# A change to a kernel

A Trainium2 kernel in raw Bass for eight cores. Each change is traced through the code before it is run; then its result is given, and at the end why.

## The inputs

From the reference program:

~~~python
kernel_name = 'mk_xattn_seq_d2_seqx_r8_2a8e5c'
~~~

The reference program's inputs, by name, type and shape, before any split over the cores:

~~~text
x: float32 [128, 64, 128]
ctx_768: float32 [128, 64, 96]
mask_BxS2_if1: int32 [128, 64]
L0_xattn_wq1: float32 [1024, 128]
L0_xattn_wk1: float32 [1024, 128]
L0_xattn_wv1: float32 [1024, 128]
L0_xattn_wo1: float32 [128, 1024]
L0_xattn_bo1: float32 [128]
L0_xattn_wq2: float32 [1024, 128]
L0_xattn_wk2: float32 [1024, 96]
L0_xattn_wv2: float32 [1024, 96]
L0_xattn_wo2: float32 [128, 1024]
L0_xattn_bo2: float32 [128]
L0_xattn_w_geglu: float32 [1024, 128]
L0_xattn_b_geglu: float32 [1024]
L0_xattn_w_ffout: float32 [128, 512]
L0_xattn_b_ffout: float32 [128]
L0_xattn_ln1_g: float32 [128]
L0_xattn_ln1_b: float32 [128]
L0_xattn_ln2_g: float32 [128]
L0_xattn_ln2_b: float32 [128]
L0_xattn_ln3_g: float32 [128]
L0_xattn_ln3_b: float32 [128]
L1_xattn_Wq: float32 [128, 1024]
L1_xattn_Wk: float32 [96, 1024]
L1_xattn_Wv: float32 [96, 1024]
L1_xattn_Wo: float32 [1024, 128]
L1_xattn_gamma: float32 [128]
L1_xattn_beta: float32 [128]
~~~

## The kernel

This version passes the check below. Parts that the changes do not touch are left out, as marked.

~~~python
from contextlib import ExitStack
import numpy as np
import concourse.bass as bass
from concourse import mybir
from concourse.alu_op_type import AluOpType as ALU
F32 = mybir.dt.float32
F32R = mybir.dt.float32r
I32 = mybir.dt.int32
ACT = mybir.ActivationFunctionType
AX_X = mybir.AxisListType.X
NCORES = 8
P = 128
ALL_NB, SEQ, D = 128, 64, 128
NB = ALL_NB // NCORES
CD = 96
BPG = 4
TOK = BPG * SEQ
TPG = TOK // P
NG = NB // BPG
ROWS = NB * SEQ
TILES = ROWS // P
# ... lines 22 to 27 left out
HALF = 512
class Attn:
    def __init__(self, name, first, heads, kw, ctx, scale):
        self.name, self.first, self.heads, self.kw, self.ctx, self.scale = name, first, heads, kw, ctx, scale
        self.narrow = heads == 16
        self.fills = ([0, 1, 2, 3], [4, 5, 6, 7]) if self.narrow else ([0, 1], [2, 3])
        self.wide = heads * SEQ
SELF = Attn("self", 0, 16, D, False, 64 ** -0.5)
CROSS = Attn("cross", NG, 16, CD, True, 64 ** -0.5)
LAST = Attn("last", 2 * NG, 8, CD, True, 128 ** -0.5)
STEPS = range(-2, LAST.first + NG + 2)
NARROW_UNITS = 2 * LAST.first
UNITS = 2 * (LAST.first + NG)
def attn(v):
    for a in (SELF, CROSS, LAST):
        if a.first <= v < a.first + NG:
            return a
    return None
def group(v):
    return v - attn(v).first
def unit_attn(u):
    return attn(u // 2) if 0 <= u < UNITS else None
def narrow(u):
    return 0 <= u < NARROW_UNITS
def scored(v, s):
    if s % 2 or not attn(v):
        return []
    if not attn(v + 1):
        return [2 * v, 2 * v + 1] if s == 0 else []
    return [2 * v + s // 2]
def scores_total(u):
    return 4 * min(u + 1, NARROW_UNITS) + 2 * max(u + 1 - NARROW_UNITS, 0)
def pv_total(u):
    return 4 * (u + 1)
FFN_NORM, END_NORM = 2 * NG, 3 * NG
def norm_slots(m):
# ... lines 64 to 78 stand in the diff
    return f if 0 <= f < NG else None
def fills(v, p):
    return [("query", v + 1, k) for k in attn(v + 1).fills[p]] if attn(v + 1) else []
def turns(u):
# ... lines 83 to 98 stand in the diff
    if f is not None:
        ffn = [("up", f, 0), ("up", f, 1)] if p == 1 else [("ffn_head", f)]
    if late(v):
        uses = q[0:1] + ffn + q[1:2] if p == 1 else val + ffn + q
    else:
        uses = q[2:3] + val[0:1] + ffn + q[3:4] + val[1:2]
# ... lines 105 to 111 left out
NORMED = {}
SPLIT_USES = ("head", "ffn_head", "fold_qk", "fold_last")
BANKS = 4
RING = {}
HIGHS = {}
for _v in STEPS:
    for _s in range(4):
        for _u in second_half(_v, _s) if _s % 2 else first_half(_v, _s):
            RING[_u] = len(RING)
            if _u[0] == "ffn_head" or _u[0] == "head" and attn(_u[1]) is not LAST:
# ... lines 122 to 135 stand in the diff
def matmul3(pe, out, w, v):
    (w_hi, w_lo), (v_hi, v_lo) = w, v
    pe.matmul(out, w_lo, v_hi, start=True, stop=False)
    pe.matmul(out, w_hi, v_lo, start=False, stop=False)
    return pe.matmul(out, w_hi, v_hi, start=False, stop=True)
def wait(eng, sem, value):
    if value > 0:
        eng.wait_ge(sem, value)
VECS = ("L1_xattn_gamma", "L1_xattn_beta", "L0_xattn_bo1", "L0_xattn_bo2", "L0_xattn_b_ffout")
NORM_COLS = ("ln1_g", "ln1_b", "ln2_g", "ln2_b", "ln3_g", "ln3_b")
def build(nc, t, out):
    with ExitStack() as stack:
        def sb(name, shape, dt=F32):
            return stack.enter_context(nc.sbuf_tensor(name, shape, dt))
        def sem(name):
            return stack.enter_context(nc.semaphore(name))
        def hi_lo(name, shape):
            return [sb(f"{name}_{n}", shape, F32R) for n in ("hi", "lo")]
        ps_s = stack.enter_context(nc.psum_tensor("ps_s", [P, 2 * HALF], F32))
        ps_o = stack.enter_context(nc.psum_tensor("ps_o", [P, 2 * HALF], F32))
# ... lines 156 to 164 left out
        xrow = sb("xrow", [P, 2, TPG, D])
# ... lines 166 to 172 left out
        moments = sb("moments", [P, TPG, 2])
        rstd = sb("rstd", [P, TPG])
        varp = sb("varp", [P, TPG])
        eps = sb("eps", [P, TPG])
        carrier = sb("carrier", [P, 1])
        mhalf = sb("mhalf", [P, TPG])
        any_key = sb("any_key", [P, TILES])
        last_eps = sb("last_eps", [P, TILES])
        row_eps = sb("row_eps", [P, TILES])
# ... lines 182 to 186 left out
        orow = sb("orow", [P, 2, TPG, D])
        w_split = {a.name: hi_lo(f"w_{a.name}", [P, 24, P]) for a in (SELF, CROSS)}
        wo_t = {a.name: sb(f"wo_{a.name}", [P, 8, D]) for a in (SELF, CROSS)}
        fold_qk = hi_lo("fold_qk", [P, LAST.heads, CD])
        wg_t = [w[:, 0:8, :] for w in w_split["self"]]
# ... lines 192 to 198 stand in the diff
        def views(buf, *parts):
            found, at = [], 0
            for rows, k, n in parts:
                found.append(buf[0:rows, at:at + k * n].rearrange("p (k n) -> p k n", k=k))
                at += k * n
            return found
        raw_self = raw_a[:, :].rearrange("p (k n) -> p k n", k=24)
# ... lines 206 to 208 left out
        def normed(use):
            if use[0] == "ffn_head":
                return FFN_NORM + use[1]
            return None if attn(use[1]) is LAST else use[1]
        def scale_shift(m):
            at = 2 * (m // NG)
            return norm_cols[:, at:at + 1], norm_cols[:, at + 1:at + 2]
        def out_bias(m):
# ... lines 217 to 224 stand in the diff
        ident_ready, const_ready, mask_step = sem("ident_ready"), sem("const_ready"), sem("mask_step")
        ones_ready = sem("ones_ready")
        self_high, self_low = sem("self_high"), sem("self_low")
        split_high, split_low = sem("split_high"), sem("split_low")
        ring_done, ring_high = sem("ring_done"), sem("ring_high")
        ring_free = [sem(f"ring_free{i}") for i in range(BANKS)]
        scores_done, max_done, shifted, exp_done = sem("scores_done"), sem("max_done"), sem("shifted"), sem("exp_done")
        sum_done, recip_done, prob_ready = sem("sum_done"), sem("recip_done"), sem("prob_ready")
        pv_done, ot_copied = sem("pv_done"), sem("ot_copied")
        half_added, resid_done = sem("half_added"), sem("resid_done")
        stat, var_ready, scaled_ready, rstd_ready = sem("stat"), sem("var_ready"), sem("scaled_ready"), sem("rstd_ready")
        centred, rows_ready, biased = sem("centred"), sem("rows_ready"), sem("biased")
        def ring_bank(use):
            return ps_ring[RING[use] % BANKS]
        def ring_release(use):
            return ring_free[RING[use] % BANKS]
        def ring_filled(eng, use):
            eng.wait_ge(ring_done, RING[use] + 1)
        def ring_empty(eng, use):
            wait(eng, ring_release(use), RING[use] // BANKS)
        def ring_read(eng, uses):
            for bank in range(BANKS):
                found = [RING[u] // BANKS for u in uses if RING[u] % BANKS == bank]
                if found:
                    eng.wait_ge(ring_free[bank], max(found) + 1)
        def tokens(v, batch, n):
            return slice(group(v) * TOK + batch * SEQ, group(v) * TOK + (batch + n) * SEQ)
        def rows_of(g):
            return x[:, g * TPG:(g + 1) * TPG, :]
        def flat(rows):
            return rows.rearrange("p t d -> p (t d)")
        def split_job(job):
            name, c = job
            if name == "ctx":
                part = slice(512 * c, 512 * c + 512)
                return kt[0:CD, part], ct[0][0:CD, part], ct[1][0:CD, part]
            if name == "wg":
                return (w[:, 4 * c:4 * c + 4, :] for w in (wg_raw, *wg_t))
# ... lines 263 to 271 stand in the diff
            if kind == "fold_qk":
                ps = bank[:, 0:4 * CD].rearrange("p (k r) -> p k r", k=4)
                mm = [(ps[:, k, :], wq_last[:, 4 * c + k, :], wk_last[:, 4 * c + k, :]) for k in range(4)]
                return ps, mm, [w[:, 4 * c:4 * c + 4, :] for w in fold_qk]
            ps = bank[0:CD, :].rearrange("p (k r) -> p k r", k=4)
            mm = [(ps[:, k, :], wv_last[:, 4 * c + k, :], wo_last[:, 4 * c + k, :]) for k in range(4)]
            return ps, mm, [w[0:CD, 4 * c:4 * c + 4, :] for w in fold_vo]
        def head_parts(use):
            ps = ring_bank(use)[:, 0:TOK]
# ... lines 281 to 286 left out
        def _(sp):
            xr = t["x"].rearrange("b s d -> (b s) d").rearrange("(t p) d -> p t d", p=P)
            orows = out.rearrange("b s d -> (b s) d").rearrange("(t p) d -> p t d", p=P)
# ... lines 290 to 302 stand in the diff
            sp.wait_ge(scores_done, scores_total(0))
            sp.dma_start(kt[0:CD, :], t["ctx"]).then_inc(ctx_loaded, 16)
            for name, at, rows in (("wq2", 0, P), ("wk2", 8, CD), ("wv2", 16, CD)):
                sp.dma_start(raw_cross[0:rows, at:at + 8, :], chunks(name)).then_inc(cross_loaded, 16)
            sp.wait_ge(scores_done, scores_total(2))
            sp.dma_start(wo_t["cross"][:, :, :], chunks("wo2")).then_inc(wo_loaded, 16)
            for e in range(2):
                sp.dma_start(mask_h[64 * e:64 * e + 64, :, :],
                             t["mask"].rearrange("(t e) s -> e t s", e=2)[e:e + 1].to_broadcast([64, TILES, SEQ]))\
                    .then_inc(mask_loaded, 16)
            sp.dma_start(mask_i, t["mask"].rearrange("(a b) s -> a (b s)", a=1)).then_inc(mask_loaded, 16)
# ... lines 314 to 330 stand in the diff
            for _ in range(WARM_UP):
                pe.matmul(ps_o[:, 0:P], ident[:, :], ident[:, :], start=True, stop=True)
            def head(use):
# ... lines 334 to 341 left out
                if m is not None:
                    pe.wait_ge(rows_ready, m + 1)
                for k in range(TPG):
# ... lines 345 to 355 stand in the diff
                for o, w, v in fold_parts(use)[1]:
                    last = pe.matmul(o, w, v, start=True, stop=True)
                last.then_inc(ring_done, 1)
# ... lines 359 to 365 stand in the diff
                for j in range(2):
                    c = 2 * i + j + (FC if kind == "gate" else 0)
                    last = matmul3(pe, ring_bank(use)[:, j * TOK:(j + 1) * TOK], [w[:, c, :] for w in wg_t],
# ... lines 369 to 380 left out
                last.then_inc(ring_done, 1)
            def queries(use):
                _, v, k = use
# ... lines 384 to 392 stand in the diff
                    ring_read(pe, LAST_FOLDS)
                rows = [f[:, v % 2, :] for f in xt]
                keys = [f[0:CD, tokens(v, 0, BPG)] for f in ct] if a.ctx else rows
# ... lines 396 to 402 stand in the diff
                last.then_inc(ring_done, 1)
            def scores(u):
                v, p = divmod(u, 2)
                a, par = attn(v), v % 2
                if p == 0:
                    ring_read(pe, [k for b in range(2) for k in fills(v - 1, b)])
                if narrow(u):
                    wait(pe, shifted, u)
                    for m in range(4):
                        for e in range(2):
                            for c in range(2):
                                for r in range(2):
                                    part, at = slice(64 * r, 64 * r + 64), (2 * p + e) * SEQ
                                    mm = pe.matmul(ps_s[64 * c:64 * c + 64, r * HALF + (2 * m + e) * SEQ:r * HALF + (2 * m + e + 1) * SEQ],
                                                   qk[part, par, 2 * m + c, at:at + SEQ],
                                                   qk[part, par, 2 * m + c, TOK + at:TOK + at + SEQ], start=True, stop=True)
                                    if (m, e) == (3, 1):
                                        mm.then_inc(scores_done, 1)
                    return
                wait(pe, shifted, max(u - 1, NARROW_UNITS))
                if p == 0:
                    pe.wait_ge(mask_step, MASK_STEPS)
                    pe.wait_ge(ones_ready, min(group(v), 1) + 1)
                for m in range(4):
                    for e in range(2):
                        for c in range(2):
                            b, h, at = 2 * p + e, 2 * m + c, p * HALF + (2 * m + e) * SEQ
                            mm = pe.matmul(ps_s[64 * c:64 * c + 64, at:at + SEQ], yt[0:a.kw + 1, par, b, h * SEQ:(h + 1) * SEQ],
                                           kt[0:a.kw + 1, tokens(v, b, 1)], start=True, stop=True)
                            if (m, e) == (3, 1):
                                mm.then_inc(scores_done, 1)
            def turn(use):
                _, u, h = use
                pe.wait_ge(prob_ready, u + 1)
                ring_empty(pe, use)
                for m in range(4):
                    at = h * HALF + m * P
                    last = pe.transpose(ring_bank(use)[:, m * P:(m + 1) * P], prob[:, u % 2, at:at + P], ident[:, :])
                last.then_inc(ring_done, 1)
            def values(use):
                _, u, h = use
# ... lines 444 to 450 stand in the diff
                if a.ctx:
                    keys = [f[0:CD, tokens(v, 2 * p, 2)] for f in ct]
                else:
# ... lines 454 to 457 left out
            def heads_out(u):
# ... lines 459 to 461 left out
                if narrow(u):
                    wait(pe, ot_copied, u)
                    for j in range(8):
                        for e in range(2):
                            for r in range(2):
                                part, h, at = slice(64 * e, 64 * e + 64), 2 * j + r, r * HALF + j * SEQ
                                mm = pe.matmul(ps_o[64 * r:64 * r + 64, e * HALF + j * SEQ:e * HALF + (j + 1) * SEQ],
                                               vt[part, u % 2, h * 64:(h + 1) * 64], pt[part, u % 2, at:at + SEQ],
                                               start=True, stop=True)
                                if j == 7:
                                    mm.then_inc(pv_done, 1)
                    return
                pe.wait_ge(ot_copied, NARROW_UNITS)
                if p == 0:
                    wait(pe, resid_done, group(v))
                for m in range(4):
                    for e in range(2):
                        for c in range(2):
                            part, h, at = slice(64 * e, 64 * e + 64), 2 * m + c, (2 * m + c) * SEQ
                            mm = pe.matmul(ps_o[64 * c:64 * c + 64, e * HALF + p * D:e * HALF + (p + 1) * D],
                                           pt[part, u % 2, at:at + SEQ], vt[part, u % 2, h * D:(h + 1) * D],
                                           start=(m == 0), stop=(m == 3))
                            if m == 3:
                                mm.then_inc(pv_done, 1)
            def project(use):
                u = use[1]
                a = unit_attn(u)
                if u in (2 * SELF.first, 2 * CROSS.first):
                    pe.wait_ge(wo_loaded, 16 if a is SELF else 32)
# ... lines 491 to 495 left out
            for v in STEPS:
                f = ffn_group(v)
                for s in range(4):
                    p, u = s // 2, 2 * v + s // 2
                    q, ffn = fills(v, p), p == 1 and f is not None
                    if s % 2 == 0:
# ... lines 502 to 506 left out
                        if late(v):
                            if p == 0 and attn(v + 1) is LAST:
                                head(("head", v + 1))
                            if p == 1:
                                for use in value_uses(u):
                                    values(use)
# ... lines 513 to 520 stand in the diff
                    if late(v):
                        if p == 0:
                            for use in value_uses(u):
# ... lines 524 to 555 left out
        def queries_out(eng, copy, use):
# ... lines 557 to 559 left out
            if a.narrow:
                copy(qk[:, par, k, :], ring_bank(use)[:, :]).then_inc(ring_release(use), 1)
            else:
                copy(yt[0:a.kw, par, :, 2 * k * SEQ:(2 * k + 2) * SEQ].rearrange("p b (h i) -> p b h i", h=2),
                     ring_bank(use)[0:a.kw, :].rearrange("p (h b i) -> p b h i", h=2, b=BPG)).then_inc(ring_release(use), 1)
        def turn_out(eng, copy, use):
            _, u, h = use
            ring_filled(eng, use)
            if u >= 2:
                eng.wait_ge(pv_done, pv_total(u - 2))
            copy(pt[:, u % 2, h * HALF:(h + 1) * HALF], ring_bank(use)[:, :]).then_inc(ring_release(use), 1)
        def values_out(eng, copy, use):
            _, u, h = use
            ring_filled(eng, use)
            if u >= 2:
                eng.wait_ge(pv_done, pv_total(u - 2))
            copy(vt[:, u % 2, h * HALF:(h + 1) * HALF], ring_bank(use)[:, :]).then_inc(ring_release(use), 1)
        @block.scalar
        def _(act):
            def copy(dst, src):
# ... lines 580 to 605 stand in the diff
                a = unit_attn(u)
                act.wait_ge(shifted, u + 1)
                p = prob[:, u % 2, 0:a.wide]
                act.activation(p, p, ACT.Exp, scale=a.scale).then_inc(exp_done, 1)
            def heads_copied(u):
                act.wait_ge(pv_done, pv_total(u))
                if u > 0:
                    ring_filled(act, ("proj", u - 1))
                copy(ot[:, :, :].rearrange("p j (e q) -> p e j q", e=2),
                     ps_o[:, :].rearrange("p (e j q) -> p e j q", e=2, j=8)).then_inc(ot_copied, 1)
            split_self(0)
            split_self(1)
            for v in STEPS:
# ... lines 619 to 624 stand in the diff
                        if use[0] == "query" and on_act(use):
                            queries_out(act, copy, use)
                        elif use[0] == "turn" and on_act(use):
                            turn_out(act, copy, use)
                        elif use[0] == "value":
                            values_out(act, copy, use)
                        elif use[0] == "gate":
# ... lines 632 to 640 stand in the diff
                        split_self(4)
                        split_self(5)
                    if (v, s) in SPLITS:
# ... lines 644 to 648 left out
                        raw, hi, _ = split_job(job)
                        copy(hi, raw).then_inc(split_high, 1)
        @block.vector
        def _(dve):
            def copy(dst, src):
                return dve.tensor_copy(dst, src)
            def low(use):
                ps, (hi, lo) = head_parts(use) if "head" in use[0] else fold_parts(use)[::2]
                m = normed(use) if "head" in use[0] else None
                if m is None:
                    dve.wait_ge(ring_high, HIGHS[use] + 1)
                    dve.tensor_tensor(lo, ps, hi, ALU.subtract).then_inc(ring_release(use), 1)
                    return
                if m == 0:
# ... lines 663 to 674 stand in the diff
                    dve.wait_ge(x_second, 16)
                elif m == 2:
                    dve.wait_ge(x_rest, 16)
                elif m >= END_NORM:
# ... lines 679 to 711 stand in the diff
                u = use[1]
                ring_filled(dve, use)
# ... lines 714 to 734 stand in the diff
                ring_read(dve, [("gate", f, i)])
                ring_filled(dve, use)
                if i == 0 and f > 0:
                    ring_filled(dve, ("down", f - 1))
                for j in range(2):
                    c = 2 * i + j
                    ins = dve.scalar_tensor_tensor(out=hidden[:, c, :], in0=ring_bank(use)[:, j * TOK:(j + 1) * TOK],
                                                   scalar=cols[:, c:c + 1], in1=gate_t[:, c, :], op0=ALU.add, op1=ALU.mult)
                ins.then_inc(ring_release(use), 1)
            def add_down(use):
                f = use[1]
                ring_filled(dve, use)
                dve.wait_ge(biased, FFN_NORM + f + 1)
                xs = flat(rows_of(f))
                dve.tensor_tensor(xs, ring_bank(use)[:, 0:TOK], xs, ALU.add).then_inc(ring_release(use), 1)
            def split_self(n):
                raw, hi, lo = self_split(n)
                dve.wait_ge(self_high, n + 1)
                dve.tensor_tensor(lo, raw, hi, ALU.subtract).then_inc(self_low, 1)
            def mask_rows():
                dve.wait_ge(mask_loaded, 48)
                dve.wait_ge(ctx_loaded, 16)
                dve.tensor_scalar(kt[CD:CD + 1, :], mask_i, 0.0, MASKED, ALU.is_equal, ALU.mult).then_inc(mask_step, 1)
# ... lines 758 to 761 left out
                dve.tensor_scalar(last_eps[:], any_key[:], 0.0, -3e38, ALU.is_equal, ALU.mult).then_inc(mask_step, 1)
                dve.wait_ge(mask_step, 4)
                dve.tensor_scalar(row_eps[:], last_eps[:], 10.0, None, ALU.mult).then_inc(mask_step, 1)
                dve.wait_ge(mask_step, 5)
                dve.tensor_tensor(last_eps[:], row_eps[:], row_eps[:], ALU.subtract).then_inc(mask_step, 1)
                dve.wait_ge(mask_step, 6)
                dve.tensor_scalar(row_eps[:], last_eps[:], EPS, None, ALU.add).then_inc(mask_step, 1)
# ... lines 769 to 781 stand in the diff
                dve.tensor_tensor(p, ps, top.unsqueeze(2).to_broadcast([P, a.heads, SEQ]), ALU.subtract).then_inc(shifted, 1)
            def sums(u):
                p, _, total = heads_of(u, prob)
                dve.wait_ge(exp_done, u + 1)
                dve.tensor_reduce(total, p, AX_X, ALU.add).then_inc(sum_done, 1)
                dve.wait_ge(sum_done, u + 1)
                dve.reciprocal(total, total).then_inc(recip_done, 1)
            dve.memset(mhalf[:], -0.5).then_inc(const_ready, 1)
            dve.memset(eps[:], EPS).then_inc(const_ready, 1)
            for v in STEPS:
                f = ffn_group(v)
                for s in range(4):
                    stats_of, rows_for = STATS_AT.get((v, s)), ROWS_AT.get((v, s))
# ... lines 795 to 811 stand in the diff
                            for w in scored(v, s - 1):
                                sums(w)
# ... lines 814 to 826 left out
                        if stats_of in FFN_NORMS:
                            norm_stats(stats_of)
                        if ffn:
# ... lines 830 to 841 stand in the diff
                        split_self(4)
                        split_self(5)
# ... lines 844 to 846 left out
        def _(pool):
# ... lines 848 to 851 left out
            pool.wait_ge(const_ready, 2)
            def root(m):
# ... lines 854 to 864 stand in the diff
                pool.wait_ge(rows_ready, m + 1)
                xs = rows_of(norm_group(m))
                pool.tensor_tensor(xs, xs, out_bias(m).unsqueeze(1).to_broadcast([P, TPG, D]), ALU.add).then_inc(biased, 1)
            def weigh(u):
# ... lines 869 to 871 left out
                pool.tensor_tensor(p, p, ssum[:, u % 2, 0:a.heads].unsqueeze(2).to_broadcast([P, a.heads, SEQ]),
                                   ALU.mult).then_inc(prob_ready, 1)
            for v in STEPS:
                for s in range(4):
                    if s % 2:
                        for w in scored(v, s - 1):
# ... lines 878 to 883 stand in the diff
                        raw, hi, lo = split_job(SPLITS[(v, s)])
                        pool.wait_ge(split_high, SPLIT_AT[SPLITS[(v, s)]] + 1)
                        pool.tensor_tensor(lo, raw, hi, ALU.subtract).then_inc(split_low, 1)
                    if (v, s) in ONES_AT:
                        k = ONES_AT[(v, s)]
                        pool.wait_ge(scores_done, scores_total(2 * (LAST.first - 2 + k) + 1))
                        pool.wait_ge(biased, v + 3)
                        pool.memset(yt[CD:CD + 1, k, :, 0:LAST.heads * SEQ], 1.0).then_inc(ones_ready, 1)
                        pool.wait_ge(ones_ready, k + 1)
def kernel(**inputs):
    import concourse.bacc as bacc
    from concourse.bass_utils import run_bass_kernel_spmd
    def whole(name):
        return np.asarray(inputs[name])
    def rows_in_chunks(w):
        return w.reshape(-1, P, w.shape[1]).transpose(1, 0, 2).reshape(P, -1)
# ... lines 900 to 906 stand in the diff
        "w_geglu": l0("w_geglu").T, "w_ffout": rows_in_chunks(l0("w_ffout").T), "b_geglu": l0("b_geglu").reshape(-1, P).T,
        "norm_cols": np.stack([l0(n) for n in NORM_COLS], axis=1),
        "vecs": np.broadcast_to(np.concatenate([whole(n) for n in VECS])[None], (P, len(VECS) * D)),
# ... lines 910 to 921 left out
~~~

## The check

Each version is built for the chip and then run in the instruction-level simulator with its race detector on. The run must end, and the outputs must be finite and agree with the reference within bounds. A version can fail by a data race, a semaphore race, a deadlock, NaN or inf, wrong values, a read of memory that it has not written, or a refusal by the build. The simulator fills memory that was never written with NaN and refuses most reads of bytes that still belong to an earlier tile.

## Change 1, to the kernel above

~~~diff
--- before.py
+++ after.py
@@ -64,15 +64,21 @@
     if m < FFN_NORM:
         return (m - 2, 0), (m - 2, 1)
     ready = m - FFN_NORM + CROSS.first + 1 if m < END_NORM else m - END_NORM + LAST.first + 1
-    return (ready, 3), (ready + 1, 0)
-NORMS = range(END_NORM + NG)
+    return (ready, 3), (ready + 1, 0 if m < END_NORM else 1)
+NORMS = range(END_NORM + NG - 1)
+TAIL_NORMS = range(END_NORM + NG - 1, END_NORM + NG + 1)
+LAST_STEP = LAST.first + NG - 1
 FFN_NORMS = range(FFN_NORM, END_NORM)
 STATS_AT = {norm_slots(m)[0]: m for m in NORMS}
 ROWS_AT = {norm_slots(m)[1]: m for m in NORMS}
 ONES_AT = {(LAST.first - 1, 2): 0, (LAST.first, 2): 1}
 BIAS_AT = {(0, 0): 0, (0, 1): 1} | {(m - 2, 2): m for m in range(2, END_NORM)}
 def norm_group(m):
-    return m % NG
+    return NG - 1 if m in TAIL_NORMS else m % NG
+def norm_tiles(m):
+    return range(m - TAIL_NORMS[0], m - TAIL_NORMS[0] + 1) if m in TAIL_NORMS else range(TPG)
+def stats_total(m):
+    return sum(len(norm_tiles(k)) + 1 for k in range(m)) + len(norm_tiles(m))
 FOLDS = {(4, 0): [("fold_qk", 0), ("fold_qk", 1)], (5, 0): [("fold_last", 0), ("fold_last", 1)]}
 def ffn_group(v):
     f = v - CROSS.first - 2
@@ -83,16 +89,20 @@
     return [("turn", u, h) for h in range(2 if narrow(u) else 1)] if unit_attn(u) else []
 def late(v):
     return attn(v + 1) is LAST or attn(v) is LAST
+def turned(v, s):
+    u = 2 * v + s // 2
+    return [u - 1] + ([u] if (v, s) == (LAST_STEP, 2) else []) if u < UNITS else []
 def value_uses(u):
     return [("value", u, h) for h in range(2)] if unit_attn(u) else []
 def first_half(v, s):
     p, u, f = s // 2, 2 * v + s // 2, ffn_group(v)
+    turn = [use for w in turned(v, s) for use in turns(w)]
     uses = [("gate", f, 0), ("gate", f, 1)] if p == 1 and f is not None else []
     if late(v):
         if p == 0 and attn(v + 1) is LAST:
             uses.append(("head", v + 1))
-        return uses + (value_uses(u) if p == 1 else []) + turns(u - 1)
-    return uses + fills(v, p)[0:2] + turns(u - 1) + FOLDS.get((v, s), [])
+        return uses + (value_uses(u) if p == 1 else []) + turn
+    return uses + fills(v, p)[0:2] + turn + FOLDS.get((v, s), [])
 def second_half(v, s):
     p, u, f = s // 2, 2 * v + s // 2, ffn_group(v)
     q, val, ffn = fills(v, p), value_uses(u), []
@@ -122,14 +132,16 @@
                 NORMED[_u] = len(NORMED)
             if _u[0] in SPLIT_USES:
                 HIGHS[_u] = len(HIGHS)
-SELF_SPLITS = [("q", 0), ("k", 0), ("q", 1), ("k", 1), ("v", 0), ("v", 1)]
+SELF_SPLITS, QK_SPLITS = 6, 4
 SPLITS = {(0, 3): ("ctx", 0), (1, 0): ("ctx", 1), (1, 1): ("q", 0), (1, 2): ("k", 0), (1, 3): ("q", 1), (2, 0): ("k", 1),
           (2, 1): ("v", 0), (2, 3): ("v", 1), (3, 1): ("wg", 0), (3, 2): ("wg", 1)}
 SPLIT_AT = {job: n for n, job in enumerate(SPLITS.values())}
 PART = {"q": 0, "k": 8, "v": 16}
 def on_act(use):
     if use[0] == "query":
-        return use[2] % 2 == 0 or (attn(use[1]).narrow and use[1] > 0)
+        if attn(use[1]) is LAST:
+            return use[2] == 0 or use[2] == 2 and ffn_group(use[1] - 1) is None
+        return use[2] % 2 == 0 or use[1] > 0
     if use[0] == "turn":
         return not narrow(use[1]) or use[2] == 0
     return use[0] == "value"
@@ -192,7 +204,6 @@
         fold_vo = [w[:, 8:16, :] for w in w_split["self"]]
         wf_t = sb("wf_t", [P, FC, P])
         norm_cols = sb("norm_cols", [P, len(NORM_COLS)])
-        turned = sb("turned", [P, TOK])
         vecs = sb("vecs", [P, len(VECS), D])
         cols = sb("cols", [P, 2 * FC])
         raw_a, raw_b = sb("raw_a", [P, 24 * P]), sb("raw_b", [P, 24 * P])
@@ -217,8 +228,8 @@
             return vecs[:, 2 + m // NG, :]
         x_first, x_second, x_rest = sem("x_first"), sem("x_second"), sem("x_rest")
         cols_loaded, vecs_loaded, mask_loaded, ctx_loaded = sem("cols_loaded"), sem("vecs_loaded"), sem("mask_loaded"), sem("ctx_loaded")
-        low_done = sem("low_done")
-        self_loaded = [sem(f"self_loaded{i}") for i in range(3)]
+        scaled = sem("scaled")
+        self_loaded = [sem(f"self_loaded{i}") for i in range(QK_SPLITS + 1)]
         wo_loaded, cross_loaded = sem("wo_loaded"), sem("cross_loaded")
         last_loaded, ffn_loaded = sem("last_loaded"), sem("ffn_loaded")
         out_sent = [sem("out_sent0"), sem("out_sent1")]
@@ -263,9 +274,7 @@
             at, rows = PART[name] + 4 * c, P if name == "q" else CD
             return (w[0:rows, at:at + 4, :] for w in (raw_cross, *w_split["cross"]))
         def self_split(n):
-            name, c = SELF_SPLITS[n]
-            at = PART[name] + 4 * c
-            return (w[:, at:at + 4, :] for w in (raw_self, *w_split["self"]))
+            return (w[:, 4 * n:4 * n + 4, :] for w in (raw_self, *w_split["self"]))
         def fold_parts(use):
             kind, c = use
             bank = ring_bank(use)
@@ -290,13 +299,13 @@
             def chunks(name, c=0, n=8):
                 return t[name].rearrange("p (k n) -> p k n", k=8)[:, c:c + n, :]
             sp.dma_start(rows_of(0), xr[:, 0:TPG, :]).then_inc(x_first, 16)
-            for c in range(2):
-                for name, at in (("wq1", 0), ("wk1", 8)):
-                    sp.dma_start(raw_self[:, at + 4 * c:at + 4 * c + 4, :], chunks(name, 4 * c, 4)).then_inc(self_loaded[c], 16)
-                if c == 0:
+            for n in range(QK_SPLITS):
+                at = slice(4 * n, 4 * n + 4)
+                sp.dma_start(raw_self[:, at, :], t["wqk1"].rearrange("p (k n) -> p k n", k=16)[:, at, :]).then_inc(self_loaded[n], 16)
+                if n == 0:
                     sp.dma_start(norm_cols[:, :], t["norm_cols"]).then_inc(cols_loaded, 16)
             sp.dma_start(rows_of(1), xr[:, TPG:2 * TPG, :]).then_inc(x_second, 16)
-            sp.dma_start(raw_self[:, 16:24, :], chunks("wv1")).then_inc(self_loaded[2], 16)
+            sp.dma_start(raw_self[:, 16:24, :], chunks("wv1")).then_inc(self_loaded[QK_SPLITS], 16)
             sp.dma_start(x[:, 2 * TPG:TILES, :], xr[:, 2 * TPG:TILES, :]).then_inc(x_rest, 16)
             sp.dma_start(flat(vecs[:]), t["vecs"]).then_inc(vecs_loaded, 16)
             sp.dma_start(wo_t["self"][:, :, :], chunks("wo1")).then_inc(wo_loaded, 16)
@@ -314,17 +323,19 @@
             sp.dma_start(cols[:, :], t["b_geglu"]).then_inc(ffn_loaded, 16)
             sp.dma_start(wf_t[:, :, :], t["w_ffout"].rearrange("p (k n) -> p k n", k=FC)).then_inc(ffn_loaded, 16)
             sp.wait_ge(scores_done, scores_total(4))
-            sp.wait_ge(self_low, len(SELF_SPLITS))
+            sp.wait_ge(self_low, SELF_SPLITS)
             for dst, name in ((wq_last, "wq3"), (wk_last, "wk3"), (wv_last, "wv3")):
                 sp.dma_start(dst, chunks(name)).then_inc(last_loaded, 16)
             sp.wait_ge(split_low, SPLIT_AT[("v", 1)] + 1)
             for dst, name in ((wg_raw, "w_geglu"), (wo_last, "wo3")):
                 sp.dma_start(dst, chunks(name)).then_inc(last_loaded, 16)
-            for g in range(NG):
-                sp.wait_ge(rows_ready, END_NORM + g + 1)
-                sp.dma_start(orows[:, g * TPG:(g + 1) * TPG, :], orow[:, g % 2, :, :]).then_inc(out_sent[g % 2], 16)
+            for m in (*NORMS[END_NORM:], *TAIL_NORMS):
+                g, tiles = norm_group(m), norm_tiles(m)
+                sp.wait_ge(rows_ready, m + 1)
+                sp.dma_start(orows[:, g * TPG + tiles[0]:g * TPG + tiles[-1] + 1, :], orow[:, g % 2, tiles[0]:tiles[-1] + 1, :])\
+                    .then_inc(out_sent[g % 2], 16)
             for p in range(2):
-                sp.wait_ge(out_sent[p], 16 * (NG // 2))
+                sp.wait_ge(out_sent[p], 16 * (NG // 2 + p))
         @block.tensor
         def _(pe):
             pe.wait_ge(ident_ready, 2)
@@ -345,11 +356,6 @@
                     src = xrow[:, m % 2, k, :] if m is not None else x[:, group(use[1]) * TPG + k, :]
                     last = pe.transpose(ring_bank(use)[:, k * P:(k + 1) * P], src, ident[:, :])
                 last.then_inc(ring_done, 1)
-            def head_split(use):
-                if normed(use) is None:
-                    ring_read(pe, [use])
-                else:
-                    pe.wait_ge(low_done, NORMED[use] + 1)
             def fold(use):
                 pe.wait_ge(last_loaded, 16 * 5)
                 ring_empty(pe, use)
@@ -359,7 +365,7 @@
             def gate_or_up(use):
                 kind, f, i = use
                 if kind == "gate":
-                    head_split(("ffn_head", f))
+                    ring_read(pe, [("ffn_head", f)])
                     if f == 0:
                         pe.wait_ge(split_low, SPLIT_AT[("wg", 1)] + 1)
                 ring_empty(pe, use)
@@ -384,9 +390,9 @@
                 a = attn(v)
                 ring_empty(pe, use)
                 if k == 0:
-                    head_split(("head", v))
-                if v == SELF.first and k in (0, 4):
-                    pe.wait_ge(self_low, 2 if k == 0 else 4)
+                    ring_read(pe, [("head", v)])
+                if v == SELF.first and k % 2 == 0:
+                    pe.wait_ge(self_low, k // 2 + 1)
                 if v == CROSS.first and k == 0:
                     pe.wait_ge(split_low, SPLIT_AT[("k", 1)] + 1)
                 if v == LAST.first and k == 0:
@@ -396,7 +402,7 @@
                 for j in range(2):
                     if a.narrow:
                         of, width = (keys, a.kw) if j else (rows, P)
-                        w, tall = [w[0:width, 8 * j + k, :] for w in w_split[a.name]], P
+                        w, tall = [w[0:width, 2 * k + j if a is SELF else 8 * j + k, :] for w in w_split[a.name]], P
                     else:
                         of, w, tall = rows, [w[:, 2 * k + j, :] for w in fold_qk], a.kw
                     last = matmul3(pe, ring_bank(use)[0:tall, j * TOK:(j + 1) * TOK], w, of)
@@ -444,7 +450,7 @@
                 v, p = divmod(u, 2)
                 a = attn(v)
                 if u == 2 * SELF.first and h == 0:
-                    pe.wait_ge(self_low, len(SELF_SPLITS))
+                    pe.wait_ge(self_low, SELF_SPLITS)
                 if u == 2 * CROSS.first and h == 0:
                     pe.wait_ge(split_low, SPLIT_AT[("v", 1)] + 1)
                 ring_empty(pe, use)
@@ -513,8 +519,9 @@
                         else:
                             for use in q[0:2]:
                                 queries(use)
-                        for use in turns(u - 1):
-                            turn(use)
+                        for w in turned(v, s):
+                            for use in turns(w):
+                                turn(use)
                         for use in FOLDS.get((v, s), []):
                             fold(use)
                         continue
@@ -580,26 +587,25 @@
                 return act.activation(dst, src, ACT.Copy)
             def high(use):
                 ps, (hi, _) = head_parts(use) if "head" in use[0] else fold_parts(use)[::2]
-                if "head" in use[0] and normed(use) is not None:
-                    ring_read(act, [use])
-                    copy(hi, turned[:]).then_inc(ring_high, 1)
-                    return
-                ring_filled(act, use)
+                if use in NORMED:
+                    act.wait_ge(scaled, NORMED[use] + 1)
+                else:
+                    ring_filled(act, use)
                 copy(hi, ps).then_inc(ring_high, 1)
             def gates(use):
                 _, f, i = use
+                ring_filled(act, use)
                 if i == 0 and f == 0:
                     act.wait_ge(ffn_loaded, 32)
                 if i == 0 and f > 0:
                     ring_read(act, [("up", f - 1, 0), ("up", f - 1, 1)])
-                ring_filled(act, use)
                 for j in range(2):
                     c = 2 * i + j
                     ins = act.activation(gate_t[:, c, :], ring_bank(use)[:, j * TOK:(j + 1) * TOK], ACT.Gelu,
                                          bias=cols[:, FC + c:FC + c + 1])
                 ins.then_inc(ring_release(use), 1)
             def split_self(n):
-                act.wait_ge(self_loaded[n // 2], 32 if n < 4 else 16)
+                act.wait_ge(self_loaded[min(n, QK_SPLITS)], 16)
                 raw, hi, _ = self_split(n)
                 copy(hi, raw).then_inc(self_high, 1)
             def exps(u):
@@ -619,6 +625,7 @@
                 f = ffn_group(v)
                 for s in range(4):
                     u = 2 * v + s // 2
+                    gated = s >= 2 and f is not None and not late(v)
                     if s % 2 == 0 and narrow(u - 2):
                         heads_copied(u - 2)
                     for use in second_half(v, s) if s % 2 else first_half(v, s):
@@ -632,9 +639,12 @@
                             gates(use)
                         elif use[0] in SPLIT_USES:
                             high(use)
-                    for w in scored(v, s):
-                        exps(w)
-                    if (v, s) == (-1, 0):
+                        if use == ("value", u, 0) and gated and s == 3:
+                            exps(u)
+                    if not gated:
+                        for w in scored(v, s):
+                            exps(w)
+                    if (v, s) == (-2, 3):
                         split_self(2)
                         split_self(3)
                     if (v, s) == (-1, 1):
@@ -663,12 +673,11 @@
                     dve.wait_ge(cols_loaded, 16)
                 ring_filled(dve, use)
                 scale, shift = scale_shift(m)
-                dve.tensor_scalar(turned[:], ps, scale, shift, ALU.mult, ALU.add).then_inc(ring_release(use), 1)
-                dve.wait_ge(ring_release(use), RING[use] // BANKS + 1)
+                dve.tensor_scalar(ps, ps, scale, shift, ALU.mult, ALU.add).then_inc(scaled, 1)
                 dve.wait_ge(ring_high, HIGHS[use] + 1)
-                dve.tensor_tensor(lo, turned[:], hi, ALU.subtract).then_inc(low_done, 1)
+                dve.tensor_tensor(lo, ps, hi, ALU.subtract).then_inc(ring_release(use), 1)
             def norm_stats(m):
-                rows = rows_of(norm_group(m)) if m < END_NORM else orow[:, m % 2, :, :]
+                rows = rows_of(norm_group(m)) if m < END_NORM else orow[:, norm_group(m) % 2, :, :]
                 if m == 0:
                     dve.wait_ge(x_first, 16)
                 elif m == 1:
@@ -679,33 +688,35 @@
                     dve.wait_ge(resid_done, m - END_NORM + 1)
                 elif m >= NG:
                     ring_read(dve, [("proj", 2 * (m - NG)), ("proj", 2 * (m - NG) + 1)])
-                for k in range(TPG):
+                for k in norm_tiles(m):
                     dve.bn_stats(stats[:, k, :], rows[:, k, :]).then_inc(stat, 1)
-                dve.wait_ge(stat, (TPG + 1) * m + TPG)
+                dve.wait_ge(stat, stats_total(m))
                 dve.memset(carrier[:], 0.0).then_inc(stat, 1)
-                for k in range(TPG):
+                for k in norm_tiles(m):
                     ins = dve.bn_aggr(moments[:, k, :], stats[:, k, :])
                 ins.then_inc(var_ready, 1)
             def norm_rows(m):
-                src = rows_of(norm_group(m)) if m < END_NORM else orow[:, m % 2, :, :]
-                dst = xrow[:, m % 2, :, :] if m < END_NORM else src
-                if 2 <= m < END_NORM:
+                src, dst = rows_of(norm_group(m)), xrow[:, m % 2, :, :]
+                if m >= 2:
                     ring_filled(dve, ("head", m - 2) if m - 2 < FFN_NORM else ("ffn_head", m - 2 - FFN_NORM))
                 dve.wait_ge(var_ready, m + 1)
-                if m < END_NORM:
-                    dve.wait_ge(rstd_ready, m + 1)
-                    for k in range(TPG):
-                        ins = dve.tensor_scalar(dst[:, k, :], src[:, k, :], moments[:, k, 0:1], rstd[:, k:k + 1], ALU.subtract, ALU.mult)
-                    ins.then_inc(rows_ready, 1)
-                    return
+                dve.wait_ge(rstd_ready, m + 1)
                 for k in range(TPG):
-                    ins = dve.scalar_tensor_tensor(out=dst[:, k, :], in0=src[:, k, :], scalar=moments[:, k, 0:1], in1=vecs[:, 0, :],
+                    ins = dve.tensor_scalar(dst[:, k, :], src[:, k, :], moments[:, k, 0:1], rstd[:, k:k + 1], ALU.subtract, ALU.mult)
+                ins.then_inc(rows_ready, 1)
+            def centre(m):
+                rows = orow[:, norm_group(m) % 2, :, :]
+                dve.wait_ge(var_ready, m + 1)
+                for k in norm_tiles(m):
+                    ins = dve.scalar_tensor_tensor(out=rows[:, k, :], in0=rows[:, k, :], scalar=moments[:, k, 0:1], in1=vecs[:, 0, :],
                                                    op0=ALU.subtract, op1=ALU.mult)
                 ins.then_inc(centred, 1)
+            def scale_out(m):
+                rows = orow[:, norm_group(m) % 2, :, :]
                 dve.wait_ge(centred, m - END_NORM + 1)
                 dve.wait_ge(rstd_ready, m + 1)
-                for k in range(TPG):
-                    ins = dve.scalar_tensor_tensor(out=dst[:, k, :], in0=dst[:, k, :], scalar=rstd[:, k:k + 1], in1=vecs[:, 1, :],
+                for k in norm_tiles(m):
+                    ins = dve.scalar_tensor_tensor(out=rows[:, k, :], in0=rows[:, k, :], scalar=rstd[:, k:k + 1], in1=vecs[:, 1, :],
                                                    op0=ALU.mult, op1=ALU.add)
                 ins.then_inc(rows_ready, 1)
             def residual(use):
@@ -714,21 +725,22 @@
                 dve.wait_ge(biased, u // 2 + 1)
                 xs = x[:, 2 * group(u // 2) + u % 2, :]
                 dve.tensor_tensor(xs, ring_bank(use)[:, 0:D], xs, ALU.add).then_inc(ring_release(use), 1)
-            def last_residual(v):
-                g = group(v)
-                dve.wait_ge(pv_done, pv_total(2 * v + 1))
+            def last_residual(v, tiles):
+                g, n = group(v), len(tiles)
+                dve.wait_ge(pv_done, pv_total(2 * v + tiles[-1]))
                 ring_read(dve, [("down", g)])
                 wait(dve, out_sent[g % 2], 16 * (g // 2))
+                at = tiles[0] * D
                 for c in range(2):
                     for e in range(2):
                         rows = slice(64 * e, 64 * e + 64)
-                        dst = flat(orow[rows, g % 2, :, :])
-                        ins = dve.tensor_tensor(dst, ps_o[64 * c:64 * c + 64, e * HALF:e * HALF + TPG * D],
-                                                dst if c else flat(x[rows, g * TPG:(g + 1) * TPG, :]), ALU.add)
+                        dst = flat(orow[rows, g % 2, tiles[0]:tiles[0] + n, :])
+                        ins = dve.tensor_tensor(dst, ps_o[64 * c:64 * c + 64, e * HALF + at:e * HALF + at + n * D],
+                                                dst if c else flat(x[rows, g * TPG + tiles[0]:g * TPG + tiles[0] + n, :]), ALU.add)
                         if c == 0:
                             ins.then_inc(half_added, 1)
                     if c == 0:
-                        dve.wait_ge(half_added, 2 * g + 2)
+                        dve.wait_ge(half_added, 2 * (g + 1 if n == TPG else NG + tiles[0]))
                 ins.then_inc(resid_done, 1)
             def products(use):
                 _, f, i = use
@@ -769,13 +781,15 @@
             def heads_of(u, buf):
                 a = unit_attn(u)
                 return buf[:, u % 2, 0:a.wide].rearrange("p (q j) -> p q j", j=SEQ), smax[:, u % 2, 0:a.heads], ssum[:, u % 2, 0:a.heads]
-            def shift(u):
+            def shift(u, between=()):
                 a = unit_attn(u)
                 p, top, _ = heads_of(u, prob)
                 ps = ps_s[:, :] if a.narrow else ps_s[:, u % 2 * HALF:(u % 2 + 1) * HALF]
                 ps = ps.rearrange("p (q j) -> p q j", j=SEQ)
                 dve.wait_ge(scores_done, scores_total(u))
                 dve.tensor_reduce(top, ps, AX_X, ALU.max).then_inc(max_done, 1)
+                for use in between:
+                    low(use)
                 dve.wait_ge(max_done, u + 1)
                 if u >= 2:
                     ring_filled(dve, turns(u - 2)[-1])
@@ -795,17 +809,26 @@
                     if s % 2 == 0:
                         if rows_for in FFN_NORMS:
                             norm_rows(rows_for)
+                        heads = [use for use in first_half(v, s) if use[0] == "head"]
                         for w in scored(v, s):
-                            shift(w)
+                            shift(w, heads)
                         for use in first_half(v, s):
                             if use[0] == "query" and not on_act(use):
                                 queries_out(dve, copy, use)
                             elif use[0] == "turn" and not on_act(use):
                                 turn_out(dve, copy, use)
-                            elif use[0] in SPLIT_USES:
+                            elif use[0] in ("fold_qk", "fold_last"):
                                 low(use)
                         if s == 2 and attn(v - 1) is LAST:
-                            last_residual(v - 1)
+                            if v <= LAST_STEP:
+                                last_residual(v - 1, range(TPG))
+                            else:
+                                for m in TAIL_NORMS:
+                                    last_residual(v - 1, norm_tiles(m))
+                                    norm_stats(m)
+                                    centre(m)
+                                for m in TAIL_NORMS:
+                                    scale_out(m)
                     else:
                         ffn = s == 3 and f is not None
                         if not ffn:
@@ -830,12 +853,15 @@
                             add_down(("down", f))
                     if stats_of is not None and stats_of not in FFN_NORMS:
                         norm_stats(stats_of)
-                    if rows_for is not None and rows_for not in FFN_NORMS:
+                    if rows_for is not None and rows_for < FFN_NORM:
                         norm_rows(rows_for)
+                    if rows_for is not None and rows_for >= END_NORM:
+                        centre(rows_for)
+                        scale_out(rows_for)
                     if (v, s) == (-2, 1):
                         split_self(0)
+                    if (v, s) == (-2, 3):
                         split_self(1)
-                    if (v, s) == (-1, 0):
                         split_self(2)
                         split_self(3)
                     if (v, s) == (-1, 1):
@@ -854,11 +880,11 @@
                 pool.wait_ge(var_ready, m + 1)
                 if m == END_NORM:
                     pool.wait_ge(mask_step, MASK_STEPS)
-                g = norm_group(m)
-                e = eps[:] if m < END_NORM else row_eps[:, g * TPG:(g + 1) * TPG]
-                pool.tensor_tensor(varp[:], moments[:, :, 1], e, ALU.add).then_inc(scaled_ready, 1)
+                g, cut = norm_group(m), slice(norm_tiles(m)[0], norm_tiles(m)[-1] + 1)
+                e = eps[:, cut] if m < END_NORM else row_eps[:, g * TPG + cut.start:g * TPG + cut.stop]
+                pool.tensor_tensor(varp[:, cut], moments[:, cut, 1], e, ALU.add).then_inc(scaled_ready, 1)
                 pool.wait_ge(scaled_ready, m + 1)
-                pool.tensor_tensor(rstd[:], varp[:], mhalf[:], ALU.pow).then_inc(rstd_ready, 1)
+                pool.tensor_tensor(rstd[:, cut], varp[:, cut], mhalf[:, cut], ALU.pow).then_inc(rstd_ready, 1)
             def add_bias(m):
                 if m == 0:
                     pool.wait_ge(vecs_loaded, 16)
@@ -878,6 +904,9 @@
                             weigh(w)
                     if (v, s) in STATS_AT:
                         root(STATS_AT[(v, s)])
+                    if (v, s) == (LAST_STEP + 1, 2):
+                        for m in TAIL_NORMS:
+                            root(m)
                     if (v, s) in BIAS_AT:
                         add_bias(BIAS_AT[(v, s)])
                     if (v, s) in SPLITS:
@@ -900,7 +929,7 @@
     l0 = lambda name: whole(f"L0_xattn_{name}")
     l1 = lambda name: whole(f"L1_xattn_{name}")
     weights = {
-        "wq1": l0("wq1").T, "wk1": l0("wk1").T, "wv1": l0("wv1").T, "wo1": rows_in_chunks(l0("wo1").T),
+        "wqk1": np.stack([l0(n).T.reshape(D, 8, P) for n in ("wq1", "wk1")], axis=2).reshape(D, -1), "wv1": l0("wv1").T, "wo1": rows_in_chunks(l0("wo1").T),
         "wq2": l0("wq2").T, "wk2": l0("wk2").T, "wv2": l0("wv2").T, "wo2": rows_in_chunks(l0("wo2").T),
         "wq3": rows_in_chunks(l1("Wq").T), "wk3": rows_in_chunks(l1("Wk").T), "wv3": rows_in_chunks(l1("Wv").T),
         "wo3": rows_in_chunks(l1("Wo")),
~~~

### Trace

1. Hunks in order.
- `norm_slots`, `NORMS`, `TAIL_NORMS`, `stats_total`: norms 15 and 16 each take one tile of group 3.
- `turned`, `first_half`: unit 23's turn moves to slot (11,2).
- Self splits: q/k interleaved, `self_loaded` and `wqk1`.
- `on_act`: some LAST queries move to VectorE.
- The SBUF buffer `turned` and `low_done` go. `scaled` is new, and `low` works in place in the ring's PSUM bank.
- SP: loads by four-chunk pieces, tail stores per tile, new `out_sent` totals.
- PE: `head_split` replaced by `ring_read`, `self_low` waits by pairs, turns through `turned`.
- ACT: `high`, `gates`, `exps` placement, earlier splits.
- DVE: `norm_rows` split into `centre` and `scale_out`, `last_residual(v, tiles)` on `ps_o`, `shift(between)`.
- Pool: `root` on column cuts. Host: `wqk1`.

2. Constants: NB=16, NG=4, TPG=2. SELF, CROSS and LAST start at 0, 4, 8, and UNITS=24. END_NORM=12, NORMS is 0..14, TAIL_NORMS is 15..16, LAST_STEP=11. Norm 12 has slots (9,3),(10,1); norm 14 has (11,3),(12,1). The tail runs at (12,2), and STEPS reaches 13. Norm 11's rows slot (9,0) does not collide with (10,1).

3. Do the tail counts agree? `stats_total(14)`=44, `stats_total(15)`=45+1=46, `stats_total(16)`=45+2+1=48. DVE posts 46 (bn_stats), 47 (memset), 48 (bn_stats), so they agree. `resid_done` is 3 after groups 0..2, then 4 and 5, as `m - END_NORM + 1` asks. `half_added` is 6, then 8 and 10, as `2 * (NG + tiles[0])` asks. `centred` and `rows_ready` reach 5 and 17. `out_sent[1]` gets one store for group 1 and two for the tail, 48 = 16*(2+1); `out_sent[0]` gets 32. The final wait takes the full sum, so the shared semaphore is harmless.

4. Can Pool and DVE clash on `moments`, `varp`, `rstd`? `root(15)` reads `moments[:, 0:1, 1]` while DVE's norm 16 writes `moments[:, 1, :]`: disjoint. `scale_out(14)` has waited `rstd_ready` 15 before moments are rewritten. Tail eps columns are 6 and 7. Closed.

5. Self weights. `np.stack(..., axis=2)` gives chunk 2k+j, and `queries` reads `2 * k + j`. Chunk 2k+j lies in split k//2, and each even k waits `k // 2 + 1`. Queries 0..7 read splits 0..3. DVE makes split 0 at (-2,1) and 1..3 at (-2,3), before group 0's fills at v=-1. ACT makes 0,1 before its loop and 2,3 at (-2,3). V splits 4,5 use `self_loaded[4]`, one DMA, 16. Does the later `wg` split overwrite live weights? Chunks 0:8 now serve queries 0..3 only, fewer than formerly. The guarding lines around that split are left out, but no longer lifetime appears.

6. `low` in place: DVE writes `ps`, posts `scaled`; ACT waits `scaled`, copies hi, posts `ring_high`; DVE then subtracts and releases. VectorE and ScalarE may access fp32 PSUM, each instruction has one PSUM tensor input, and the bank is handed over by waits. PE reaches the bank again only through `ring_empty`. ACT processes only older ring uses before `high`, so no cycle closes here. `ring_read` of the head covers hi and lo.

7. `shift(w, heads)`: are heads dropped or repeated? First-half heads exist for v=7..10 at s=0, where `scored(v, 0)` has one unit. Each head is handled once. The head matmul does not need the shift's second half in the printed lines.

8. `gated` is true only at v=6, s=2 and 3. `scored(6,2)` is [13]; at s=3 u=13 and `value(13,0)` exists, so `exps(13)` runs once. Ring uses up to that value need only releases from slots up to (6,2) and ACT's own, so a DVE waiting on `exp_done` does not block it.

9. `on_act`: LAST k=2 goes to DVE for v=8..10 and ACT for v=11. DVE's second-half query handling is partly left out; nothing printed shows a loss.

10. Turns: at (11,2), `turned` is [22,23]. Pool's weigh at (11,1) covers both. Ring order is value22 twice, value23 twice, turn22, turn23; turn22 needs value22_0 released and turn23 needs value22_1. `turn_out(23)` waits on pv of unit 21. At (12,0) u=24 and the list is empty. Unit 23's turn is issued once.

11. `last_residual` at (12,2). For tile 0: `dve.wait_ge(pv_done, pv_total(2 * v + tiles[-1]))` with v=11 gives pv_total(22)=92. It then reads `ps_o[..., e * HALF + at : e * HALF + at + n * D]`, columns 0:128 of bank e. Unit 23 writes `ps_o[64 * c:64 * c + 64, e * HALF + p * D:...]` with p=1, columns 128:256 of the same banks and the same partitions. Bytes are disjoint, and unit 22's data is complete at 92.
Is the bank free? One HALF is 512 fp32 = 2 KiB, exactly one bank. The Trainium skill, on PSUM, says two engines on one bank × quadrant collide even at different columns, and that guarding must be by bank.

12. Does another wait order unit 23 before that read? `ring_read` of ("down",3) concerns v=9. `out_sent[1]` ≥ 16 concerns group 1. `half_added` and `resid_done` are DVE's own. `scale_out(14)` waits `rstd_ready`, from Pool, on norm 14. `sums(23)` precedes the turn. None follows `heads_out(23)`. In the other direction, `heads_out(23)` has `if p == 0: wait(pe, resid_done, ...)`, which p=1 skips, and `ot_copied` 16 is old. The head lines 459 to 461 are left out. The old code waited pv_total(23)=96 for the whole group, which closed this pair.

13. Could step 12 be harmless by time? With both turns in one slot, unit 23's matmuls can follow 22's closely, and DVE may wake at 92 while they write. DVE's norm 14 work might delay it, but that is timing, not an order. Tile 1 waits 96 and is safe. The second use of `start=(m == 0)` clears bits, not unit 22's data, so values do not change by that route.

14. Weighing: counts, slots and handshakes close. What remains is tile 0's DVE read of `ps_o` banks 0 and 1 beside PE's writes of unit 23 into the same banks, with no semaphore between. Whether the detector judges by bank or by byte decides; by bank it is a conflict. The forecast is a PSUM bank conflict, with a pass as the alternative.

Verdict before the run: it fails with a data race (chance of passing: 42 in 100).

### Result

The version failed with a data race.

~~~text
PsumBankConflict: PSUM bank conflict (core 0): DVE READ(ps_o) and the earlier PE WRITE(ps_o) both use PSUM bank 2, partitions 0-31, and nothing orders them: the earlier instruction is PE instruction #2375 and engine DVE is only synchronized with PE instructions through #2362.
Prior Instruction I-2998 :  PE Matmult out=[dt.float32@ps_o_set+128:[[1024, 64], [1, 128]]] in=[dt.float32@vt_set+1792:[[2048, 64], [1, 128]], dt.float32@pt_set+1408:[[2048, 64], [1, 64]]] start_tensor_calc=False stop_tensor_calc=True tile_size=(64, 64) tile_position=(0, 0)  update:S[pv_done]++1
Current Instruction I-4239 : DVE TensorTensor wait:S[out_sent1]>=16 out=[dt.float32@orow_set+256:[[512, 64], [1, 128]]] in=[dt.float32@ps_o_set:[[1024, 64], [1, 128]], dt.float32@x_rows_set+768:[[1024, 64], [1, 128]]] op=AluOpType.add  update:S[half_added]++1
~~~

## Trying a fix

Steps 11 and 12 found this. PE #2375 is unit 23's write at ps_o+128; DVE's tile 0 read starts at ps_o, in the same bank 2, and is synchronized only through #2362. The `tiles[-1]` wait set it off; tile 0 needs unit 23's full pv_done count too.

~~~diff
--- before.py
+++ after.py
@@ -728,5 +728,5 @@
             def last_residual(v, tiles):
                 g, n = group(v), len(tiles)
-                dve.wait_ge(pv_done, pv_total(2 * v + tiles[-1]))
+                dve.wait_ge(pv_done, pv_total(2 * v + 1))
                 ring_read(dve, [("down", g)])
                 wait(dve, out_sent[g % 2], 16 * (g // 2))
~~~

With v=11 both tiles now wait for 96, so every unit 23 write to ps_o precedes the first residual read. Whole groups already waited for this count. No printed line makes unit 23 wait for the tail residual, so a deadlock is unlikely. The per-tile norms, scales and stores stay, with unchanged counts. The remaining risk is a hidden fault in those tail steps, whose totals agree in the printed code. Chance of passing: 90 in 100.

The patched version passed the check.

The pass confirms that waiting for 96 orders unit 23's writes before tile 0's read without a deadlock; the patched version was not run on a chip. It cures the fault by restoring the old wait for this one residual. It gives up the overlap of tile 0's residual with unit 23's matmuls, while the per-tile norms and stores stay. Keeping that overlap would need unit 23's output in banks other than unit 22's.

## Why change 1 failed

The deciding rule, from both the message and the Trainium skill on PSUM, is that two engines must be ordered per bank × quadrant, not per byte. Before the change one residual served both tiles, and its wait for `pv_total(2 * v + 1)` protected these lines. The skill reports a hardware error and wrong read data even at disjoint columns, so a chip would be harmed whenever the accesses overlap in time (not run).

The trace in hindsight. The forecast of the trace was right, and steps 11 and 12 decided it.

Step 14's "`ps_o` banks 0 and 1" counts within the tensor; the message numbers banks over the whole PSUM. Step 14 also left open whether the detector judges "by bank or by byte"; the message settles that as by bank.

Step 12 partly rested on left-out lines of `heads_out`. The message's "nothing orders them", with the PE write as the earlier of the two, confirms that they add no order for this pair. Steps 5 and 9 also leaned on left-out lines. The patched version passed, so the check found no second fault behind this one.

To carry over. When one wait for a whole group's PSUM results is split into a wait per part, check whether the producer of the next part writes the same bank × quadrant while the first part is read, even if the columns are disjoint.
